# A change to a kernel

A Trainium2 kernel in raw Bass. Each change is traced through the code before it is run; then its result is given, and at the end why.

## The inputs

From the reference program:

~~~python
kernel_name = 'mk_adaln_d2_jaxref_r8_0a8568'
~~~

The reference program's inputs, by name, type and shape:

~~~text
L0_attn_x: float32 [8, 512, 128]
L0_attn_ddlerp_w: float32 [128, 128]
L0_attn_mix_r: float32 [128]
L0_attn_mix_k: float32 [128]
L0_attn_mix_v: float32 [128]
L0_attn_mix_g: float32 [128]
L0_attn_mix_w: float32 [128]
L0_attn_r_w: float32 [128, 128]
L0_attn_k_w: float32 [128, 128]
L0_attn_v_w: float32 [128, 128]
L0_attn_g_w: float32 [128, 128]
L0_attn_w_w: float32 [128, 128]
L0_attn_out_w: float32 [128, 128]
L0_attn_gn_weight: float32 [128]
L0_attn_gn_bias: float32 [128]
L0_ffn_ln_scale: float32 [128]
L0_ffn_ln_bias: float32 [128]
L0_ffn_gate_w: float32 [8, 128]
L0_ffn_Wg: float32 [8, 128, 256]
L0_ffn_Wu: float32 [8, 128, 256]
L0_ffn_Wd: float32 [8, 256, 128]
L0_ffn_sWg: float32 [128, 256]
L0_ffn_sWu: float32 [128, 256]
L0_ffn_sWd: float32 [256, 128]
L0_c: float32 [8, 128]
L0_wmod: float32 [128, 768]
L1_attn_pos_emb: float32 [1024, 128]
L1_attn_global_memory: float32 [1, 64, 128]
L1_attn_conv_w: float32 [128, 128, 4]
L1_attn_conv_b: float32 [128]
L1_attn_gate_w: float32 [256, 128]
L1_attn_gate_b: float32 [128]
L1_attn_out_w: float32 [128, 128]
L1_attn_out_b: float32 [128]
L1_ffn_Wgate: float32 [128, 8]
L1_ffn_bgate: float32 [8]
L1_ffn_W1: float32 [8, 128, 256]
L1_ffn_b1: float32 [8, 256]
L1_ffn_W2: float32 [8, 128, 256]
L1_ffn_b2: float32 [8, 256]
L1_ffn_Wg: float32 [8, 256, 256]
L1_ffn_bg: float32 [8, 256]
L1_ffn_Wl: float32 [8, 256, 256]
L1_ffn_bl: float32 [8, 256]
L1_ffn_W3: float32 [8, 256, 128]
L1_ffn_b3: float32 [8, 128]
L1_c: float32 [8, 128]
L1_wmod: float32 [128, 768]
~~~

## The kernel

This version passes the check below. Parts that the changes do not touch are left out, as marked.

~~~python
from contextlib import ExitStack
import concourse.bass as bass
from concourse import mybir
F32 = mybir.dt.float32
I32 = mybir.dt.int32
U32 = mybir.dt.uint32
ALU = mybir.AluOpType
ACT = mybir.ActivationFunctionType
AX = mybir.AxisListType.X
P = 128
NB, T = 8, 512
NT = T // P
H, DH = 16, 8
E, F = 8, 256
FC = F // P
# ... lines 16 to 18 left out
NHG = H // HG
CAP = NB * T + P
MAXB = 2 * NB * T // P + E
YPAD = 2 * NB * T
ROW = P + 2
HB = 4
PASSES = MAXB // (2 * HB)
L1 = PASSES * 2 * HB
# ... lines 27 to 31 left out
C_ID, C_CEN, C_AVG, C_ONE, C_TRI, C_HEAD, C_IOTA = 0, P, 2 * P, 3 * P, 4 * P, 5 * P, 5 * P + H
C_BASE = C_IOTA + E
C_DST = C_BASE + E
C_BLK = C_DST + 2 * NT
NC = C_BLK + MAXB
W_DD, W_R, W_K, W_V, W_G, W_W, W_O = range(7)
M_GA, M_SB, M_CB, M_GB = range(4)
def build(nc, io):
    nc.disable_value_cache = True
    with ExitStack() as ctx:
        def sb(name, shape, dt=F32):
            return ctx.enter_context(nc.sbuf_tensor(name, shape, dt))
        def sem(name):
            return ctx.enter_context(nc.semaphore(name))
        bank = [ctx.enter_context(nc.psum_tensor(f"bank{i}", [P, 512], F32)) for i in range(8)]
        consts = sb("consts", [P, NC])
        ident, center, avg = consts[:, C_ID:C_ID + P], consts[:, C_CEN:C_CEN + P], consts[:, C_AVG:C_AVG + P]
# ... lines 49 to 52 left out
        b12 = sb("b12", [P, E, 2 * F])
# ... lines 54 to 57 left out
        mrow = sb("mrow", [P, 4, P])
# ... lines 59 to 65 left out
        w0uv = sb("w0uv", [P, E, 2 * F])
        w0d = sb("w0d", [P, E, FC, P])
        w12 = sb("w12", [P, E, 2 * F])
        wgl = sb("wgl", [P, E, FC, 2 * F])
        w1d = sb("w1d", [P, E, FC, P])
        bgl = w0uv
        b3 = w0d[:, 0:4, :, :].rearrange("p a c n -> p (a c) n")
# ... lines 73 to 80 left out
        X = x[:, :, :]
        xh = sb("xh", [P, NT, P])
        hh = sb("hh", [P, 2, T])
        acc, h2T = hh[:, 0, :].rearrange("p (t d) -> p t d", t=NT), hh[:, 1, :]
        pay = sb("pay", [P, 2, NT, ROW])
# ... lines 86 to 95 left out
        oT = w0d_rows[:, 2, :]
# ... lines 97 to 104 left out
        region = sb("region", [P, H, T])
        xm = [region[:, 8 * i:8 * i + 8, :].rearrange("p a (c k) -> p (a c) k", k=2 * P) for i in range(2)]
        yin = rows[:, 6:8, :].rearrange("p a n -> p (a n)").rearrange("p (t k d) -> p t k d", t=NT, k=2)
        mods = region[0:NB, 0:4, :].rearrange("b (l x) n -> b l x n", l=2)[:, :, 0, :].rearrange("b l (k d) -> b l k d", k=4)
# ... lines 109 to 111 left out
        kv, st, rS, pr = (region[:, 2 * i:2 * i + 2, :] for i in range(4))
        late = wgl[:, :, :, :].rearrange("p e c n -> p (e c) n")
        xrs, xvs = (xr, late[:, 0, :]), (xv, late[:, 1, :])
        kSs, decs = (kS, late[:, 2, :]), (dec, late[:, 3, :])
        gss = (gs, late[:, 4, :])
        sq, accS = late[:, 5, :], late[:, 6, :]
        xa, xha, xd, on = (late[:, i, :].rearrange("p (t d) -> p t d", t=NT) for i in range(7, 11))
# ... lines 119 to 125 stand in the diff
        bT = rows[:, 8:10, :].rearrange("p a (c n) -> p (a c) n", c=2)
        bO = rows[:, 10:12, :].rearrange("p a (c n) -> p (a c) n", c=2)
        bG = region[:, 0:2, :].rearrange("p a (c n) -> p (a c) n", c=2)
        bY = region[:, 2:4, :].rearrange("p h (k d) -> p h k d", k=HB)
        bYb = region[:, 4, :].rearrange("p (k d) -> p k d", k=HB)
        gnr = sb("gnr", [P, 3, NT * H])
        owg = sb("owg", [P, P])
        obg = sb("obg", [1, P])
        lg = sb("lg", [P, NT, E])
        srt, ex = sb("srt", [P, NT, E]), sb("ex", [P, NT, E])
        idx = sb("idx", [P, NT, E], U32)
# ... lines 137 to 149 left out
        tab = sb("tab", [1, 2, MAXB], I32)
        padrow = sb("padrow", [1, E], I32)
        vaug = [sb(f"vaug{i}", [P, NT, H, DH + 1]) for i in range(2)]
        gaug = [sb(f"gaug{i}", [P, H, DH + 1]) for i in range(2)]
        eG = hh[:, :, :].rearrange("p a (h k) -> p a h k", h=HG)
        eL = sb("eL", [P, 2, HG, P])[:, :, :, :]
        eS = (eG, eL)
        mx = sb("mx", [P, 4, HG])
        pvn = y1[:, 0:2 * P].rearrange("p (s h c) -> p s h c", s=2, h=H)
        rec = sb("rec", [P, 2, H])
# ... lines 160 to 173 stand in the diff
                assert name in names, name
                self[name] = sem(name)
                return self[name]
        S = Semaphores()
# ... lines 178 to 180 left out
        def bc(ap, n, axis):
            ap = ap.unsqueeze(axis)
            shape = list(ap.shape)
            shape[axis] = n
            return ap.to_broadcast(shape)
        loads = [(consts[:, :], io["consts"]), (vecs[:, :], io["vecs"]), (cT[:, :, :], io["cT"]),
                 (wmod[:, :, :], io["wmod"]), (wa0[:, :, :], io["wa0"]), (gate0[:, :], io["gate0"]),
                 (gatec[:, 1, :], io["gate1"]), (rbias[:, 1, :], io["bgate"].partition_broadcast(P)),
                 (wsh[:, :], io["wsh"]), (wshd[:, :, :], io["wshd"]), (w0uv[:, :, :], io["w0uv"]),
                 (w0d[:, :, :, :], io["w0d"]),
                 (posT[:, :], io["posT"]), (convw[:, :, :], io["convw"]), (gtT[:, G:2 * G], io["gmT"]),
# ... lines 192 to 201 stand in the diff
        SCALE = float(DH) ** -0.5
        NU = NT * 2 * NHG
        STEP_OF, total_steps = {}, 0
# ... lines 205 to 211 left out
        def attention_rows(eng, front, step):
            front(0, 0)
            step(0, 0, True, False, True)
            with eng.Fori(0, NB // 2 - 1) as g:
                step(g * 2 + 1, 1, True, True, True)
# ... lines 217 to 222 stand in the diff
            step(0, 0, True, False, True, False)
            step(1, 1, True, True, True, False)
            step(2, 0, True, True, True, True)
            with eng.Fori(1, NB // 2 - 1) as g:
                step(g * 2 + 1, 1, True, True, True, True)
                step(g * 2 + 2, 0, True, True, True, True)
            step(NB - 1, 1, True, True, False, True)
            step(NB, 0, False, True, False, True)
# ... lines 231 to 236 stand in the diff
                sp.dma_start(dst, src).then_inc(S["load_w"], 16)
            sp.wait_ge(S["mod_done"], MOD_STEPS)
            sp.dma_start(io["mods"].rearrange("l b n -> b l n"), mods.rearrange("b l k d -> b l (k d)")).then_inc(S["mod_st"], 16)
            sp.wait_ge(S["mod_st"], 16)
# ... lines 241 to 263 stand in the diff
                sp.dma_start(xa, one(xsrc, b).squeeze(0)).then_inc(S["load_a"], 16)
            def front(b, p):
                load_a(b)
            def step(i, p, units, prev, nxt, prev2):
                if nxt:
                    sp.wait_ge(S["a_xh1"], i * NT + NT)
                    settled(sp)
                    load_a(i + 1)
                if prev2:
                    sp.dma_start(xd, one(xres, i - 2).squeeze(0)).then_inc(S["load_d"], 16)
                    sp.dma_start(mgd, one(io["mods"][0, :, M_GB * P:(M_GB + 1) * P], i - 2).squeeze(0).partition_broadcast(P)).then_inc(S["load_d"], 16)
                if prev:
                    sp.dma_start(X, one(xsrc, i - 1).squeeze(0)).then_inc(S["load_b0"], 16)
                    sp.dma_start(mrow[:, :, :].rearrange("p k d -> p (k d)"),
                                 one(io["mods"][0, :, :], i - 1).squeeze(0).partition_broadcast(P)).then_inc(S["load_b0"], 16)
                if prev2:
                    sp.wait_ge(S["b_x"], (i - 2) * 2 + 2)
                    settled(sp)
                    sp.dma_start(one(xres, i - 2).squeeze(0), xd).then_inc(S["st_x0"], 16)
                    sp.wait_ge(S["st_x0"], (i - 2) * 16 + 16)
                    settled(sp)
                if prev:
                    sp.wait_ge(S["a_h2"], (i - 1) * 2 + 2)
                    settled(sp)
                    sp.dma_start(one(xres, i - 1).squeeze(0), X).then_inc(S["st_a"], 16)
                    sp.wait_ge(S["st_a"], (i - 1) * 16 + 16)
# ... lines 290 to 295 stand in the diff
            def load_front(b):
                sp.dma_start(xf, one(xres, b).squeeze(0)).then_inc(S["load_f"], 16)
                sp.dma_start(yin, one(yres, b).squeeze(0)).then_inc(S["load_f"], 16)
                sp.dma_start(mgb, one(io["mods"][0, :, M_GB * P:(M_GB + 1) * P], b).squeeze(0).partition_broadcast(P)).then_inc(S["load_f"], 16)
            def store_front(b):
                sp.wait_ge(S["c_x0"], b * 3 + 3)
                settled(sp)
                sp.dma_start(one(xres, b).squeeze(0), xf).then_inc(S["st_xf"], 16)
                sp.wait_ge(S["st_xf"], b * 16 + 16)
                settled(sp)
# ... lines 306 to 308 left out
            def step(i, p, units, prev, nxt):
# ... lines 310 to 313 left out
                if prev:
                    sp.dma_start(X, one(xres, i - 1).squeeze(0)).then_inc(S["load_k"], 16)
                    sp.dma_start(mrow[:, :, :].rearrange("p k d -> p (k d)"),
                                 one(io["mods"][1, :, :], i - 1).squeeze(0).partition_broadcast(P)).then_inc(S["load_k"], 16)
                if nxt:
                    store_front(i + 1)
                if prev:
                    sp.wait_ge(S["c_h2"], (i - 1) * 2 + 2)
                    settled(sp)
                    sp.dma_start(one(xres, i - 1).squeeze(0), X).then_inc(S["st_x1"], 16)
                    sp.wait_ge(S["st_x1"], (i - 1) * 16 + 16)
# ... lines 325 to 344 stand in the diff
            V = nc.vector
            def ln_stats(src, s, b, stats=stats, mv=mv):
                for t in range(NT):
                    V.bn_stats(stats[:, t, :], src[:, t, :]).then_inc(S[s], 1)
                v.wait_ge(S[s], b * 8 + 4)
                settled(v)
# ... lines 351 to 353 left out
            def router(layer, b, eps, half):
# ... lines 355 to 367 left out
                v.wait_ge(S["a_lg" if layer == 0 else "c_lg"], b + 1)
                if layer == 0:
                    v.wait_ge(S["a_rs3"], 2 * b + 2)
                    link(V.tensor_tensor(lg[:, :, :], ps, bc(rstd[:, :], E, 2), ALU.mult))
                    link(V.tensor_tensor(lg[:, :, :], lg[:, :, :], bc(rbias[:, 0, :], NT, 1), ALU.add))
                else:
                    link(V.tensor_tensor(lg[:, :, :], ps, bc(rbias[:, 1, :], NT, 1), ALU.add))
                settled(v)
                for t in range(NT):
                    link(V.max(srt[:, t, :], lg[:, t, :]), wait=t == NT - 1)
# ... lines 378 to 391 stand in the diff
                link(V.tensor_scalar(rsm[:, 1, :], rsm[:, 1, :], 1.0, None, ALU.add))
                link(V.reciprocal(rsm[:, 2, :], rsm[:, 1, :]))
                link(V.tensor_tensor(rsm[:, 3, :], rsm[:, 2, :], ex[:, :, 1], ALU.mult))
                link(V.tensor_copy(pay[:, :, :, P].rearrange("p k t -> p k t"), rsm[:, 2:4, :]))
            def place(layer, b):
                s = S["q_f"]
                n = [0]
                def link(ins):
                    n[0] += 1
                    ins.then_inc(s, 1)
                    v.wait_ge(s, (b + layer * NB) * Q_STEPS + n[0])
# ... lines 403 to 413 left out
                link(V.tensor_reduce(slotf[:, :, :].rearrange("p k t -> p (k t)"), oh[:, :, :, :].rearrange("p k t e -> p (k t) e"),
                                     axis=AX, op=ALU.add))
# ... lines 416 to 420 left out
            def tables(layer):
# ... lines 422 to 427 left out
                blk = consts[0:1, C_BLK:C_BLK + MAXB]
# ... lines 429 to 448 left out
            def experts(l):
                def m(x):
                    return S["m_" + x]
                def first(h):
                    for k in range(HB):
                        n = g * 2 * HB + h * HB + k
                        if l == 1:
                            v.wait_ge(m("up"), n + 1)
                            V.tensor_tensor(bS[:, k, :], bank[k][:, :], b12[:, bass.ds(ex_of[h][k], 1), :].squeeze(1), ALU.add).then_inc(m("s"), 1)
                            v.wait_ge(m("s"), n - L1 + 1)
                            V.tensor_tensor(bZ[:, k, :], bS[:, k, 0:F], bS[:, k, F:2 * F], ALU.mult).then_inc(m("z"), 1)
                        else:
                            v.wait_ge(m("g"), n + 1)
                            V.tensor_tensor(bZ[:, k, :], bG[:, k, :], bank[k][:, F:2 * F], ALU.mult).then_inc(m("z"), 1)
                def second(h):
                    for k in range(HB + 1):
                        n = g * 2 * HB + h * HB + k
                        if k < HB:
                            v.wait_ge(m("dn"), n - L1 + 1)
                            V.tensor_tensor(bS[:, k, :], bank[k][:, :], bgl[:, bass.ds(ex_of[h][k], 1), :].squeeze(1), ALU.add).then_inc(m("s2"), 1)
# ... lines 469 to 471 left out
                def last(h):
                    for k in range(HB):
                        n = g * 2 * HB + h * HB + k
                        v.wait_ge(m("out"), g * 2 * HB + (h + 1) * HB)
# ... lines 476 to 497 stand in the diff
                V.tensor_tensor(y, y, bc(gate, NT, 1), ALU.mult).then_inc(S[sem_], 1)
                v.wait_ge(S[sem_], 3 * b + 2)
                V.tensor_tensor(X, X, y, ALU.add).then_inc(S[sem_], 1)
                v.wait_ge(S[sem_], 3 * b + 3)
# ... lines 502 to 510 left out
            for i, w in enumerate((W_R, W_V)):
                for j in range(DH):
                    src = wa0[:, w, :].rearrange("p (h c) -> p h c", c=DH)[:, :, j]
# ... lines 514 to 564 left out
            def gate(b, p):
                v.wait_ge(S["a_tg"], b + 1)
                V.scalar_tensor_tensor(out=gss[p], in0=tg, scalar=1.0, in1=bank[2][:, :], op0=ALU.add,
                                       op1=ALU.mult).then_inc(S["a_gs"], 1)
# ... lines 569 to 608 left out
                V.tensor_tensor(h2, xh[:, :, :], bc(mrow[:, M_CB, :], NT, 1), ALU.mult).then_inc(S["a_h2"], 1)
                v.wait_ge(S["a_h2"], 2 * b + 1)
                V.tensor_tensor(h2, h2, bc(mrow[:, M_SB, :], NT, 1), ALU.add).then_inc(S["a_h2"], 1)
# ... lines 612 to 615 left out
                V.tensor_tensor(a_sb[:, c, :], s_sb[:, c, :], bank[(1, 5)[c]][:, :], ALU.mult).then_inc(S["b_a"], 1)
# ... lines 617 to 622 left out
                V.tensor_tensor(xd, xd, acc, ALU.add).then_inc(S["b_x"], 1)
# ... lines 624 to 688 left out
            def unit_max(b, u):
                src = (u // NHG) % 2
# ... lines 691 to 697 left out
            def less_max(b, u, first):
                src = (u // NHG) % 2
# ... lines 700 to 702 left out
                last = max(w for w in range(-NU, u) if (w % NU // NHG) % 2 == src and w % 2 == u % 2)
# ... lines 704 to 780 left out
            V.memset(eL, 0.0).then_inc(S["prep_v"], 1)
            v.wait_ge(S["prep_v"], 31)
# ... lines 783 to 793 stand in the diff
            def ln_scale(s_stats, s_rs, b, veps=veps, mv=mv, rstd=rstd):
                p.wait_ge(S[s_stats], 8 * b + 8)
                settled(p)
# ... lines 797 to 806 left out
            def scatter(l, b, k):
                if k == 0:
                    p.wait_ge(S["a_h2" if l == 0 else "c_h2"], 2 * b + 2)
                    p.wait_ge(S["q_f"], (b + l * NB) * Q_STEPS + Q_STEPS)
                else:
                    p.wait_ge(S["copied"], b + l * NB + 1)
# ... lines 813 to 830 stand in the diff
                ln_scale("a_st1", "a_rs1", b, vepsf, mvf, rstdf)
                normalise("a_xh1", b, xha, xa, mvf, rstdf)
            def decay(b, p_):
                p.wait_ge(S["a_tz"], b + 1)
                settled(p)
                G_.tensor_scalar(decs[p_], decs[p_], 1.0, DECAY, ALU.add, ALU.mult).then_inc(S["a_dec"], 1)
            def received(b, j, first):
# ... lines 838 to 915 left out
        def _(a):
            A = nc.scalar
# ... lines 918 to 961 left out
            def step(i, p, units, prev, nxt, prev2):
                n, b, c, q = i + 1, i - 1, i - 2, 1 - p
                for t in range(TICKS):
# ... lines 965 to 968 left out
                    if nxt:
# ... lines 970 to 976 left out
                            decay(n, q)
                        if t == 13:
# ... lines 979 to 986 stand in the diff
                    if prev:
                        if t == 7:
                            a.wait_ge(S["a_onT"], b + 1)
                            A.activation(y1, bank[5][:, :], ACT.Identity, scale=gnv[:, 0:1], bias=gnv[:, 1:2]).then_inc(S["a_y1"], 1)
                        if t == 14:
                            second_copy(0, b)
                            a.wait_ge(S["a_h2p"], b + 1)
                            A.activation(h2T, bank[5][:, :], ACT.Copy).then_inc(S["a_h2T"], 1)
            recurrent_rows(a, front, step)
            def experts(l):
                def m(x):
                    return S["m_" + x]
                def num(h, k):
# ... lines 1000 to 1006 stand in the diff
                def gate(h, k):
                    if l == 0:
                        a.wait_ge(m("up"), num(h, k) + 1)
                        A.activation(bG[:, k, :], bank[k][:, 0:F], ACT.Silu).then_inc(m("g"), 1)
                    else:
                        a.wait_ge(m("s2"), num(h, k) - L1 + 1)
                        A.activation(bG[:, k, :], bS[:, k, 0:F], ACT.Silu).then_inc(m("g"), 1)
                def weigh(h, k):
                    if l == 0:
                        a.wait_ge(m("out"), num(h, HB - 1) + 1)
                    else:
                        a.wait_ge(m("yb"), num(h, k) - L1 + 2)
                    src = bank[7][:, k * P:(k + 1) * P] if l == 0 else bYb[:, k, :]
# ... lines 1020 to 1058 stand in the diff
                A.activation(xTs[p], bank[2][:, :], ACT.Identity, scale=col(1, 1, b), bias=col(1, 0, b)).then_inc(S["c_hT"], 1)
            def compressed(b):
                a.wait_ge(S["c_conv"], b + 1)
                A.activation(gtT[:, 0:G], bank[2][:, 0:G], ACT.Identity, bias=vec(V_CONVB)).then_inc(S["c_comp"], 1)
            def local_values(b, p):
                a.wait_ge(S["c_va_t"], b + 1)
                A.activation(vaug[p][:, :, :, 0:DH].rearrange("p t h c -> p (t h) c"),
                             bank[2][:, :].rearrange("p (a c) -> p a c", c=DH), ACT.Copy).then_inc(S["c_va"], 1)
            def global_values(b, p):
                a.wait_ge(S["c_gaug_t"], b + 1)
                A.activation(gaug[p][:, :, 0:DH], bank[2][:, 0:P].rearrange("p (h c) -> p h c", c=DH), ACT.Copy).then_inc(S["c_gaug"], 1)
            def exps(b, u):
                src = (u // NHG) % 2
# ... lines 1072 to 1094 left out
            def step(i, p, units, prev, nxt):
                b, q = i - 1, 1 - p
                for u in range(NU):
# ... lines 1098 to 1116 left out
                    if prev:
                        if u == 18:
                            gate_tanh(b)
                        if u == 27:
                            second_copy(1, b)
                        if u == 28:
# ... lines 1123 to 1130 stand in the diff
        def _(t_):
            M = nc.tensor.matmul
            def tile(i):
                return slice(i * P, (i + 1) * P)
            def transposes(out_bank, src):
                for t in range(NT):
                    ins = nc.tensor.transpose(out_bank[:, tile(t)], src[:, t, :], ident)
# ... lines 1138 to 1182 left out
            def gate(b):
                mixed(b, bank[2], W_G, 1, "a_g")
# ... lines 1185 to 1207 left out
            def up(b, c):
                M(bank[(0, 2)[c]][:, :], wsh[:, tile(c)], h2T, start=True, stop=True)
                M(bank[(1, 5)[c]][:, :], wsh[:, F + c * P:F + (c + 1) * P], h2T, start=True, stop=True).then_inc(S["b_uv"], 1)
            def step(i, p, units, prev, nxt, prev2):
                a, b, c, q = i + 1, i - 1, i - 2, 1 - p
                for t in range(TICKS):
# ... lines 1214 to 1249 left out
                    if prev:
# ... lines 1251 to 1253 left out
                        if t == 9:
                            t_.wait_ge(S["a_owg"], b + 1)
                            t_.wait_ge(S["a_y"], b + 1)
                            if prev2:
                                t_.wait_ge(S["b_x"], 2 * c + 1)
                            project(bank[6], y1, 0).then_inc(S["a_proj"], 1)
                        if t == 14:
                            t_.wait_ge(S["a_h2"], 2 * b + 2)
                            transposes(bank[5], h2).then_inc(S["a_h2p"], 1)
            recurrent_rows(t_, front, step)
            def experts(l):
                def m(x):
                    return S["m_" + x]
# ... lines 1267 to 1285 stand in the diff
                    if k >= 2:
                        t_.wait_ge(m(s_free), n - 1)
                    for c in range(FC):
                        ins = nc.tensor.transpose(bank[5 + k % 2][:, tile(c)], src[:, k, tile(c)], ident)
                    ins.then_inc(m(s_out), 1)
                def second(h, k):
                    t_.wait_ge(m("zT"), num(h, k) + 1)
                    for c in range(FC):
                        ins = M(bank[k][:, :], bT[:, k, tile(c)], wgl[:, bass.ds(ex_of[h][k], 1), c, :].squeeze(1), start=c == 0, stop=c == FC - 1)
                    ins.then_inc(m("dn"), 1)
                def out(h, k):
                    t_.wait_ge(m("zT" if l == 0 else "oT"), num(h, k) - l * L1 + 1)
                    if k == 0:
                        t_.wait_ge(m("y" if l == 0 else "yb"), num(h, 0) - l * L1 + 1)
                    w = w0d if l == 0 else w1d
                    for c in range(FC):
# ... lines 1302 to 1330 stand in the diff
                            turn(h, 0, bO, "o", "to", "oT")
                            turn(h, 1, bO, "o", "to", "oT")
                            out(h, 0)
                            turn(h, 2, bO, "o", "to", "oT")
                            out(h, 1)
# ... lines 1336 to 1349 stand in the diff
                transposes(bank[2], xhf).then_inc(S["c_tr"], 1)
            def compress(b, p):
                t_.wait_ge(S["c_xT"], b + 1)
                for k in range(4):
                    ins = M(bank[2][:, 0:G], convw[:, k, :], xTs[p][:, k:4 * G:4], start=k == 0, stop=k == 3)
# ... lines 1355 to 1363 left out
            def scores(b, p, u, first):
                t, src, hg = u // (2 * NHG), (u // NHG) % 2, u % NHG
                last = max(w for w in range(-NU, u) if score_bank(w) == score_bank(u))
# ... lines 1367 to 1378 left out
            def turn(b, u, first):
                src = (u // NHG) % 2
                t_.wait_ge(S["c_exp"], steps(b, u))
                if u >= 2 or not first:
                    t_.wait_ge(S["c_ev"], b * NU + u - 1)
                for h in range(HG):
                    ins = nc.tensor.transpose(bank[3 + u % 2][:, tile(h)], eS[src][:, u % 2, h, :], ident)
                ins.then_inc(S["c_tr2"], 1)
            def values(b, p, u):
                t, src, hg = u // (2 * NHG), (u // NHG) % 2, u % NHG
# ... lines 1389 to 1458 left out
def kernel(**inputs):
# ... lines 1460 to 1464 left out
    ins = {}
# ... lines 1466 to 1486 left out
    pad = np.zeros((2 * E * P, ROW), np.float32)
# ... lines 1488 to 1506 left out
    io = {n: nc.dram_tensor("in_" + n, a.shape, F32, kind="ExternalInput").ap() for n, a in ins.items()}
    io["out"] = nc.dram_tensor("out_x", (NB, T, P), F32, kind="ExternalOutput").ap()
    io["xres"] = nc.dram_tensor("xres", (NB, T, P), F32, kind="Internal").ap()
    io["mods"] = nc.dram_tensor("mods", (2, NB, 4 * P), F32, kind="Internal").ap()
    io["slots"] = nc.dram_tensor("slots", (E * CAP + E * P, ROW), F32, kind="Internal").ap()
    io["y"] = nc.dram_tensor("y", (YPAD + 2 * E * P, P), F32, kind="Internal").ap()
# ... lines 1513 to 1515 left out
~~~

## The check

Each version is built for the chip and then run in the instruction-level simulator with its race detector on. The run must end, and the outputs must be finite and agree with the reference within bounds. A version can fail by a data race, a semaphore race, a deadlock, NaN or inf, wrong values, a read of memory that it has not written, or a refusal by the build. The simulator fills memory that was never written with NaN and refuses most reads of bytes that still belong to an earlier tile. The race detector takes semaphore waits and drains, with what follows from them, as order. Queue order serves between TensorE's matmuls and transposes, except in the row-tile case below; on another engine it does not order a compute instruction's write after an earlier compute instruction's read, whatever the distance. It also counts as data races, when nothing orders them, two engines on one PSUM bank and 32-partition quadrant, reads included; two matmuls from different row tiles of one tiling mode into one bank and quadrant; and two Pool instructions in which different Q7 cores both read or both write the same 16 partitions, the cores being counted from each operand's start partition. A wait on an engine's compute instruction covers its earlier compute instructions. Most reads of SBUF or PSUM bytes last written under another tensor's name are refused, padding included.

## Change 1, to the kernel above

~~~diff
--- before.py
+++ after.py
@@ -119,7 +119,8 @@
         mgd = late[:, 11, 0:P]
         s_sb = late[:, 12:14, :]
         a_sb = late[:, 14:16, :]
-        xin = sb("xin", [P, 2, HB, ROW])
+        xins = (sb("xin", [P, 2, HB, ROW])[:, :, :, :],
+                region[:, 5:8, :].rearrange("p a n -> p (a n)")[:, 0:2 * HB * ROW].rearrange("p (h k n) -> p h k n", h=2, k=HB))
         bxT = rows[:, 0:2, :]
         bS = rows[:, 2:6, :]
         bZ = rows[:, 6:8, :].rearrange("p a (c n) -> p (a c) n", c=2)
@@ -160,14 +161,15 @@
         names = ("settled prep_q load_w load_x stored silu_c mod_mm mod_ev mod_done mod_st load_m prep_p prep_v small_mm small_ev "
                  "a_st1 a_rs1 a_xh1 a_tr a_hT a_d a_dd a_t1 a_t2 a_e a_A a_B a_xr a_xv a_k a_kS a_z a_tz a_dec a_g "
                  "a_tg a_gs a_vrep a_rrep a_kv a_scan a_rS a_pr a_acc a_sq a_gn a_on a_onT a_y1 a_owg a_y a_proj a_x "
-                 "a_st2 a_rs2 a_xh2 a_h2 a_st3 a_rs3 a_h2p a_h2T a_lg r0 r0d r0x "
-                 "b_uv b_su b_a b_y b_acc b_x load_xr load_y load_ym c_x0 st_x0 st_x1 st_xf load_f load_k load_a load_b0 load_d st_a a_ac f_x pad load_b "
-                 "m_tab q_m q_p q_f sc0 sc1 pay_free copied "
+                 "a_st2 a_rs2 a_xh2 a_h2 a_st3 a_rs3 a_h2p a_h2T a_lg r0 r_sorted r_exp "
+                 "b_uv b_su b_a b_y b_acc b_x c_x0 st_x0 st_x1 st_xf load_f load_k load_a load_b0 load_d st_a a_ac f_x pad load_b "
+                 "m_tab q_m q_p q_f scattered pay_free copied "
                  "c_st1 c_rs1 c_xh1 c_tr c_hT c_xT c_conv c_comp c_gaug_t c_gaug c_gm c_xm c_va_t c_va "
                  "c_S c_mx c_sub c_exp c_tr2 c_ev c_pv c_rec c_nrm c_ntr c_nev c_gate c_tm c_dl c_mix c_oT c_owg "
                  "c_proj c_x c_st2 c_rs2 c_xh2 c_h2p c_h2T c_lg r1 r1d r1x r1t r1w "
                  "c_h2").split()
         M_NAMES = "ldA ldB scA scB tin xT up s z tz zT dn s2 g o to oT out yb y".split()
+        names += [f"load_y{b}" for b in range(NB // 2)]
         names += ["m_" + n for n in M_NAMES]
         class Semaphores(dict):
             def __missing__(self, name):
@@ -192,10 +194,13 @@
                  (gwT[:, :, :], io["gwT"]), (wo1[:, :], io["wo1"]), (outb[:, :], io["outb"]),
                  (w12[:, :, :], io["w12"]), (w1d[:, :, :, :], io["w1d"]),
                  (io["slots"][E * CAP:E * CAP + E * P, :], io["padrows"][E * P:2 * E * P, :])]
-        late_loads = [(b12[:, :, :], io["b12"]), (bgl[:, :, :], io["bgl"]), (b3, io["b3"])]
+        LOADS_B = 5
         rows_of = lambda ap: ap.rearrange("b (t p) d -> b p t d", p=P)
         xsrc, xres = rows_of(io["x"]), rows_of(io["xres"])
         yres = io["y"][0:YPAD, :].rearrange("(b t p k) d -> b p t k d", b=NB, t=NT, k=2)
+        xall = region[:, NB:2 * NB, :].rearrange("p b (t d) -> p b t d", t=NT)
+        gball = w0d[:, 4:8, :, :].rearrange("p a c n -> p (a c) n")
+        yall = wgl[:, :, :, :].rearrange("p b c (t d) -> p b (c t d)", d=P).rearrange("p b (t k d) -> p b t k d", t=NT, k=2)
         xout = io["out"].rearrange("b (t p) d -> b p t d", p=P)
         SCAT = 2 * NT * 16
         TAB_STEPS, Q_STEPS, MOD_STEPS = 17, 12, 6
@@ -217,6 +222,14 @@
                 step(g * 2 + 2, 0, True, True, True)
             step(NB - 1, 1, True, True, False)
             step(NB, 0, False, True, False)
+        def passes(eng, l, body):
+            with eng.Fori(0, PASSES // 2) as i:
+                body(i * 2 + l * PASSES, 0, False)
+                body(i * 2 + (l * PASSES + 1), 1, False)
+            body((l + 1) * PASSES - 1, 0, True)
+        def blk(ap, l, g, h, k):
+            n = (g - l * PASSES) * 2 * HB + h * HB + k
+            return ap[:, n:n + 1] if isinstance(n, int) else ap[:, bass.ds(n, 1)]
         TICKS = 2 * DH
         def recurrent_rows(eng, front, step):
             front(0, 0)
@@ -231,6 +244,9 @@
             step(NB + 1, 1, False, False, False, True)
         def settled(eng):
             eng.sem_inc(S["settled"], 1)
+        def pad_rows(eng, e):
+            r = eng.value_load(padrow[0:1, e:e + 1], min_val=e * CAP, max_val=e * CAP + NB * T)
+            eng.dma_start(io["slots"][bass.ds(r, P), :], io["padrows"][e * P:(e + 1) * P, :]).then_inc(S["pad"], 16)
         @block.sync
         def _(sp):
             for dst, src in loads:
@@ -241,23 +257,30 @@
             def load_mods(l, b):
                 sp.dma_start(mrow[:, :, :].rearrange("p k d -> p (k d)"),
                              io["mods"][l, bass.ds(b, 1), :].squeeze(0).partition_broadcast(P)).then_inc(S["load_m"], 16)
-            def blocks(l):
+            def blocks(l, then=()):
                 sp.wait_ge(S["m_tab"], (l + 1) * TAB_STEPS)
-                sp.wait_ge(S[f"sc{l}"], NB * SCAT)
-                for e in range(E):
-                    r = sp.value_load(padrow[0:1, e:e + 1], min_val=e * CAP, max_val=e * CAP + NB * T)
-                    sp.dma_start(io["slots"][bass.ds(r, P), :], io["padrows"][e * P:(e + 1) * P, :]).then_inc(S["pad"], 16)
+                sp.wait_ge(S["scattered"], (l + 1) * NB * SCAT)
+                for e in range(E // 2):
+                    pad_rows(sp, e)
                 sp.wait_ge(S["pad"], (l + 1) * E * 16)
-                def load_half(h, block_of):
+                def load_half(g, p, h):
                     for k in range(HB):
-                        r = sp.value_load(tab[0:1, 0, block_of(h * HB + k)], min_val=0, max_val=E * CAP + (E - 1) * P)
-                        sp.dma_start(xin[:, h, k, :], io["slots"][bass.ds(r, P), :]).then_inc(S["m_ld" + "AB"[h]], 16)
-                for h in range(2):
-                    load_half(h, lambda i: slice(i, i + 1))
-                with sp.Fori(l * PASSES + 1, (l + 1) * PASSES) as g:
+                        r = sp.value_load(blk(tab[0:1, 0, :], l, g, h, k), min_val=0, max_val=E * CAP + (E - 1) * P)
+                        sp.dma_start(xins[p][:, h, k, :], io["slots"][bass.ds(r, P), :]).then_inc(S["m_ld" + "AB"[h]], 16)
+                def load_next(g, p):
                     for h in range(2):
-                        sp.wait_ge(S["m_sc" + "AB"[h]], g * 16 * HB)
-                        load_half(h, lambda i: bass.ds((g - l * PASSES) * 2 * HB + i, 1))
+                        sp.wait_ge(S["m_sc" + "AB"[h]], (g - 1) * 16 * HB)
+                        settled(sp)
+                        load_half(g, p, h)
+                for p in range(2):
+                    for h in range(2):
+                        load_half(l * PASSES + p, p, h)
+                for dst, src in then:
+                    sp.dma_start(dst, src).then_inc(S["load_b"], 16)
+                with sp.Fori(1, PASSES // 2) as i:
+                    load_next(i * 2 + l * PASSES, 0)
+                    load_next(i * 2 + (l * PASSES + 1), 1)
+                load_next((l + 1) * PASSES - 1, 0)
             def one(ap, b):
                 return ap[b:b + 1] if isinstance(b, int) else ap[bass.ds(b, 1)]
             def load_a(b):
@@ -290,6 +313,7 @@
                     settled(sp)
             recurrent_rows(sp, front, step)
             sp.dma_start(wgl[:, :, :, :], io["wgl"]).then_inc(S["load_b"], 16)
+            sp.dma_start(b12[:, :, :], io["b12"].partition_broadcast(P)).then_inc(S["load_b"], 16)
             blocks(0)
             for half in "AB":
                 sp.wait_ge(S["m_sc" + half], PASSES * 16 * HB)
@@ -325,20 +349,17 @@
                     settled(sp)
             attention_rows(sp, front, step)
             sp.wait_ge(S["q_f"], 2 * NB * Q_STEPS)
-            for dst, src in late_loads:
-                sp.dma_start(dst, src.partition_broadcast(P)).then_inc(S["load_b"], 16)
-            blocks(1)
+            blocks(1, [(bgl[:, :, :], io["bgl"].partition_broadcast(P)), (b3, io["b3"].partition_broadcast(P)),
+                       (gball, io["mods"][1, :, M_GB * P:(M_GB + 1) * P].partition_broadcast(P))]
+                      + [(xall[:, b, :, :], xres[b]) for b in range(NB)])
             for half in "AB":
                 sp.wait_ge(S["m_sc" + half], 2 * PASSES * 16 * HB)
-            sp.sem_inc(S["stored"], 16)
-            with sp.Fori(0, NB) as b:
-                sp.wait_ge(S["stored"], b * 16 + 16)
-                sp.dma_start(X, xres[bass.ds(b, 1), :, :, :].squeeze(0)).then_inc(S["load_xr"], 16)
-                sp.dma_start(yin, yres[bass.ds(b, 1), :, :, :, :].squeeze(0)).then_inc(S["load_y"], 16)
-                load_mods(1, b)
+            for b in range(NB):
+                sp.dma_start(yall[:, b, :, :, :], yres[b]).then_inc(S[f"load_y{b // 2}"], 16)
+            for b in range(NB):
                 sp.wait_ge(S["f_x"], b * 3 + 3)
-                sp.dma_start(xout[bass.ds(b, 1), :, :, :].squeeze(0), X).then_inc(S["stored"], 16)
-            sp.wait_ge(S["stored"], NB * 16 + 16)
+                sp.dma_start(xout[b], xall[:, b, :, :]).then_inc(S["stored"], 16)
+            sp.wait_ge(S["stored"], NB * 16)
         Xf = X.rearrange("p t d -> p (t d)")
         @block.vector
         def _(v):
@@ -378,14 +399,14 @@
                 settled(v)
                 for t in range(NT):
                     link(V.max_index(idx[:, t, :], srt[:, t, :], lg[:, t, :]), wait=t == NT - 1)
-                V.tensor_tensor(ex[:, :, :], srt[:, :, :], bc(srt[:, :, 0], E, 2), ALU.subtract).then_inc(S[f"r{layer}d"], 1)
+                V.tensor_tensor(ex[:, :, :], srt[:, :, :], bc(srt[:, :, 0], E, 2), ALU.subtract).then_inc(S["r_sorted"], 1)
                 link(V.tensor_copy(idxf[:, :, :], idx[:, :, :]))
                 for k in range(2):
                     link(V.tensor_tensor(oh[:, k, :, :], bc(iota, NT, 1), bc(idxf[:, :, k], E, 2), ALU.is_equal))
                 V.tensor_tensor(msum[:, :, :], oh[:, 0, :, :], oh[:, 1, :, :], ALU.add).then_inc(S["q_m"], 1)
                 assert n[0] == R_STEPS[layer] - 6, n[0]
             def weights(layer, b, eps, link):
-                v.wait_ge(S[f"r{layer}x"], b + 1)
+                v.wait_ge(S["r_exp"], b + layer * NB + 1)
                 link(V.tensor_reduce(rsm[:, 0, :], ex[:, :, :], axis=AX, op=ALU.add))
                 link(V.scalar_tensor_tensor(out=rsm[:, 1, :], in0=rsm[:, 0, :], scalar=eps, in1=ex[:, :, 1],
                                             op0=ALU.mult, op1=ALU.add))
@@ -476,22 +497,26 @@
                         V.tensor_tensor(bYb[:, k, :], bank[7][:, k * P:(k + 1) * P], b3[:, bass.ds(ex_of[h][k], 1), :].squeeze(1), ALU.add).then_inc(m("yb"), 1)
                 v.wait_ge(m("tab"), (l + 1) * TAB_STEPS)
                 if l == 1:
-                    v.wait_ge(S["load_b"], 16 * len(late_loads) + 16)
+                    v.wait_ge(S["load_b"], 16 * (LOADS_B + NB))
                     v.sem_inc(m("yb"), 1)
-                with v.Fori(l * PASSES, (l + 1) * PASSES) as g:
-                    ex_of = [[v.value_load(tab[0:1, 1, bass.ds((g - l * PASSES) * 2 * HB + h * HB + k, 1)], min_val=0, max_val=E - 1)
-                              for k in range(HB)] for h in range(2)] if l else None
-                    for h in range(2):
-                        if l == 0:
-                            first(h)
-                    if l == 1:
+                def body(g_, p, last_):
+                    nonlocal g, ex_of
+                    g = g_
+                    if l == 0:
+                        first(0)
+                        first(1)
+                    else:
+                        ex_of = [[v.value_load(blk(tab[0:1, 1, :], l, g, h, k), min_val=0, max_val=E - 1)
+                                  for k in range(HB)] for h in range(2)]
                         first(0)
                         second(0)
                         first(1)
                         last(0)
                         second(1)
                         last(1)
-            def add_experts(b, sem_, X, gate):
+                g = ex_of = None
+                passes(v, l, body)
+            def add_experts(b, sem_, X, gate, yin=yin):
                 y = yin[:, :, 0, :]
                 V.tensor_tensor(y, y, yin[:, :, 1, :], ALU.add).then_inc(S[sem_], 1)
                 v.wait_ge(S[sem_], 3 * b + 1)
@@ -783,11 +808,9 @@
             attention_rows(v, front, step)
             tables(1)
             experts(1)
-            with v.Fori(0, NB) as b:
-                v.wait_ge(S["load_xr"], 16 * b + 16)
-                v.wait_ge(S["load_y"], 16 * b + 16)
-                v.wait_ge(S["load_m"], 16 * b + 16)
-                add_experts(b, "f_x", X, mrow[:, M_GB, :])
+            for b in range(NB):
+                v.wait_ge(S[f"load_y{b // 2}"], 32)
+                add_experts(b, "f_x", xall[:, b, :, :], gball[:, b, :], yall[:, b, :, :, :])
         @block.gpsimd
         def _(p):
             G_ = nc.gpsimd
@@ -813,18 +836,19 @@
                 settled(p)
                 for t in range(NT):
                     p.indirect_dma_start(io["slots"], bass.IndirectOffsetOnAxis(ap=slot[:, k, t:t + 1], axis=0),
-                                         pay[:, k, t, :], None).then_inc(S[f"sc{l}"], 16)
+                                         pay[:, k, t, :], None).then_inc(S["scattered"], 16)
             def scattered(l, b):
-                p.wait_ge(S[f"sc{l}"], b * SCAT + SCAT)
+                p.wait_ge(S["scattered"], (b + l * NB) * SCAT + SCAT)
                 p.sem_inc(S["pay_free"], 1)
             def results(l):
-                with p.Fori(l * PASSES, (l + 1) * PASSES) as g:
+                def body(g, par, last):
                     for h, half in enumerate("AB"):
                         for k in range(HB):
                             p.wait_ge(S["m_y"], g * 2 * HB + h * HB + k + 2)
                             settled(p)
-                            p.indirect_dma_start(io["y"], bass.IndirectOffsetOnAxis(ap=xin[:, h, k, P + 1:P + 2].bitcast(U32), axis=0),
+                            p.indirect_dma_start(io["y"], bass.IndirectOffsetOnAxis(ap=xins[par][:, h, k, P + 1:P + 2].bitcast(U32), axis=0),
                                                  bY[:, h, k, :], None).then_inc(S["m_sc" + half], 16)
+                passes(p, l, body)
             p.wait_ge(S["mod_done"], MOD_STEPS)
             p.sem_inc(S["pay_free"], 1)
             def norm_first(b):
@@ -979,8 +1003,8 @@
                             gate_tanh(n)
                     if prev2:
                         if t == 1:
-                            a.wait_ge(S["r0d"], c + 1)
-                            A.activation(ex[:, :, :], ex[:, :, :], ACT.Exp).then_inc(S["r0x"], 1)
+                            a.wait_ge(S["r_sorted"], c + 1)
+                            A.activation(ex[:, :, :], ex[:, :, :], ACT.Exp).then_inc(S["r_exp"], 1)
                             for k in range(FC):
                                 a.wait_ge(S["b_uv"], c * FC + k + 1)
                                 A.activation(s_sb[:, k, :], bank[(0, 2)[k]][:, :], ACT.Silu).then_inc(S["b_su"], 1)
@@ -1000,7 +1024,7 @@
                     return g * 2 * HB + h * HB + k
                 def inputs_T(h):
                     a.wait_ge(m("tin"), 2 * g + h + 1)
-                    A.activation(bxT[:, h, :], bank[4][:, :], ACT.Copy).then_inc(m("xT"), 1)
+                    A.activation(bxT[:, h % 2, :], bank[4][:, :], ACT.Copy).then_inc(m("xT"), 1)
                 def turned(h, k, s_in, s_out):
                     a.wait_ge(m(s_in), num(h, k) + 1 - (L1 if s_in == "to" else 0))
                     A.activation(bT[:, k, :], bank[5 + k % 2][:, 0:2 * P], ACT.Copy).then_inc(m(s_out), 1)
@@ -1020,39 +1044,56 @@
                     A.activation(bY[:, h, k, :], src, ACT.Copy, scale=xin[:, h, k, P:P + 1]).then_inc(m("y"), 1)
                 if l == 0:
                     a.sem_inc(m("y"), 1)
-                with a.Fori(l * PASSES, (l + 1) * PASSES) as g:
+                def gates(*hk):
+                    for h, k in hk:
+                        gate(h, k)
+                def weighs(h):
+                    for k in range(HB):
+                        weigh(h, k)
+                def z_T(*hk):
+                    for h, k in hk:
+                        turned(h, k, "tz", "zT")
+                def body(g_, p, last):
+                    nonlocal g, xin
+                    g, xin = g_, xins[p]
                     if l == 0:
-                        for h in range(2):
-                            inputs_T(h)
-                            for k in range(HB):
-                                gate(h, k)
-                                if k >= 2:
-                                    turned(h, k - 2, "tz", "zT")
-                            for k in range(HB - 2, HB):
-                                turned(h, k, "tz", "zT")
-                            for k in range(HB):
-                                weigh(h, k)
+                        gates((0, 0), (0, 1), (0, 2), (0, 3))
+                        inputs_T(1)
+                        z_T((0, 0), (0, 1), (0, 2))
+                        gate(1, 0)
+                        z_T((0, 3))
+                        gates((1, 1), (1, 2), (1, 3))
+                        weighs(0)
+                        if not last:
+                            inputs_T(2)
+                        z_T((1, 0), (1, 1), (1, 2), (1, 3))
+                        weighs(1)
                     else:
                         def middle(h):
-                            turned(h, 0, "tz", "zT")
-                            turned(h, 1, "tz", "zT")
+                            z_T((h, 0), (h, 1))
                             gate(h, 0)
-                            turned(h, 2, "tz", "zT")
+                            z_T((h, 2))
                             gate(h, 1)
-                            turned(h, 3, "tz", "zT")
-                            gate(h, 2)
-                            gate(h, 3)
+                            z_T((h, 3))
+                            gates((h, 2), (h, 3))
                         def end(h):
                             for k in range(HB):
                                 turned(h, k, "to", "oT")
-                            for k in range(HB):
-                                weigh(h, k)
-                        inputs_T(0)
+                            weighs(h)
                         inputs_T(1)
                         middle(0)
                         end(0)
                         middle(1)
+                        if not last:
+                            inputs_T(2)
                         end(1)
+                a.wait_ge(S["m_tab"], (l + 1) * TAB_STEPS)
+                a.wait_ge(S["scattered"], (l + 1) * NB * SCAT)
+                for e in range(E // 2, E):
+                    pad_rows(a, e)
+                g, xin = l * PASSES, None
+                inputs_T(0)
+                passes(a, l, body)
             experts(0)
             def modulate_front(b, p):
                 a.wait_ge(S["c_tr"], b + 1)
@@ -1123,8 +1164,8 @@
                             a.wait_ge(S["c_h2p"], b + 1)
                             A.activation(h2T1, bank[2][:, :], ACT.Copy).then_inc(S["c_h2T"], 1)
                         if u == 30:
-                            a.wait_ge(S["r1d"], b + 1)
-                            A.activation(ex[:, :, :], ex[:, :, :], ACT.Exp).then_inc(S["r1x"], 1)
+                            a.wait_ge(S["r_sorted"], b + NB + 1)
+                            A.activation(ex[:, :, :], ex[:, :, :], ACT.Exp).then_inc(S["r_exp"], 1)
             attention_rows(a, front, step)
             experts(1)
         @block.tensor
@@ -1267,19 +1308,21 @@
                 def num(h, k):
                     return g * 2 * HB + h * HB + k
                 def inputs_T(h):
-                    t_.wait_ge(m(("ldA", "ldB")[h]), (g + 1) * 16 * HB)
+                    g_, x_ = g + h // 2, xins[par ^ (h // 2)]
+                    t_.wait_ge(m(("ldA", "ldB")[h % 2]), (g_ + 1) * 16 * HB)
                     for k in range(HB):
-                        ins = nc.tensor.transpose(bank[4][:, tile(k)], xin[:, h, k, 0:P], ident)
+                        ins = nc.tensor.transpose(bank[4][:, tile(k)], x_[:, h % 2, k, 0:P], ident)
                     ins.then_inc(m("tin"), 1)
-                def up(h):
-                    t_.wait_ge(m("xT"), 2 * g + h + 1)
-                    for k in range(HB):
-                        w = (w0uv if l == 0 else w12)[:, bass.ds(ex_of[h][k], 1), :].squeeze(1)
-                        if h and l == 0:
-                            t_.wait_ge(m("z"), num(h, k) - HB + 1)
-                        if h and l == 1:
-                            t_.wait_ge(m("s2"), num(h, k) - L1 - HB + 1)
-                        M(bank[k][:, :], bxT[:, h, tile(k)], w, start=True, stop=True).then_inc(m("up"), 1)
+                def up(h, k):
+                    if k == 0:
+                        ex_of[h] = [t_.value_load(blk(tab[0:1, 1, :], l, g, h, k), min_val=0, max_val=E - 1) for k in range(HB)]
+                        t_.wait_ge(m("xT"), 2 * g + h + 1)
+                    w = (w0uv if l == 0 else w12)[:, bass.ds(ex_of[h][k], 1), :].squeeze(1)
+                    if h and l == 0:
+                        t_.wait_ge(m("z"), num(h, k) - HB + 1)
+                    if h and l == 1:
+                        t_.wait_ge(m("s2"), num(h, k) - L1 - HB + 1)
+                    M(bank[k][:, :], bxT[:, h, tile(k)], w, start=True, stop=True).then_inc(m("up"), 1)
                 def turn(h, k, src, s_in, s_out, s_free):
                     n = num(h, k) - (L1 if s_in == "o" else 0)
                     t_.wait_ge(m(s_in), n + 1)
@@ -1302,29 +1345,45 @@
                         ins = M(bank[7][:, tile(k)], bT[:, k, tile(c)], w[:, bass.ds(ex_of[h][k], 1), c, :].squeeze(1), start=c == 0, stop=c == FC - 1)
                     ins.then_inc(m("out"), 1)
                 t_.wait_ge(S["m_tab"], (l + 1) * TAB_STEPS)
-                with t_.Fori(l * PASSES, (l + 1) * PASSES) as g:
-                    ex_of = [[t_.value_load(tab[0:1, 1, bass.ds((g - l * PASSES) * 2 * HB + h * HB + k, 1)], min_val=0, max_val=E - 1)
-                              for k in range(HB)] for h in range(2)]
+                def ups(h):
+                    for k in range(HB):
+                        up(h, k)
+                def z_turn(*hk):
+                    for h, k in hk:
+                        turn(h, k, bZ, "z", "tz", "zT")
+                def body(g_, p, last):
+                    nonlocal g, par
+                    g, par = g_, p
                     if l == 0:
-                        for h in range(2):
-                            inputs_T(h)
-                            up(h)
-                            turn(h, 0, bZ, "z", "tz", "zT")
-                            turn(h, 1, bZ, "z", "tz", "zT")
-                            out(h, 0)
-                            turn(h, 2, bZ, "z", "tz", "zT")
-                            out(h, 1)
-                            turn(h, 3, bZ, "z", "tz", "zT")
-                            out(h, 2)
-                            out(h, 3)
+                        ups(0)
+                        inputs_T(1)
+                        z_turn((0, 0), (0, 1))
+                        out(0, 0)
+                        z_turn((0, 2))
+                        up(1, 0)
+                        out(0, 1)
+                        z_turn((0, 3))
+                        up(1, 1)
+                        out(0, 2)
+                        up(1, 2)
+                        out(0, 3)
+                        up(1, 3)
+                        if not last:
+                            inputs_T(2)
+                        z_turn((1, 0), (1, 1))
+                        out(1, 0)
+                        z_turn((1, 2))
+                        out(1, 1)
+                        z_turn((1, 3))
+                        out(1, 2)
+                        out(1, 3)
                     else:
                         def middle(h):
-                            turn(h, 0, bZ, "z", "tz", "zT")
-                            turn(h, 1, bZ, "z", "tz", "zT")
+                            z_turn((h, 0), (h, 1))
                             second(h, 0)
-                            turn(h, 2, bZ, "z", "tz", "zT")
+                            z_turn((h, 2))
                             second(h, 1)
-                            turn(h, 3, bZ, "z", "tz", "zT")
+                            z_turn((h, 3))
                             second(h, 2)
                             second(h, 3)
                         def end(h):
@@ -1336,14 +1395,18 @@
                             turn(h, 3, bO, "o", "to", "oT")
                             out(h, 2)
                             out(h, 3)
-                        inputs_T(0)
-                        up(0)
+                        ups(0)
                         inputs_T(1)
                         middle(0)
-                        up(1)
+                        ups(1)
                         end(0)
                         middle(1)
+                        if not last:
+                            inputs_T(2)
                         end(1)
+                g, par, ex_of = l * PASSES, 0, [None, None]
+                inputs_T(0)
+                passes(t_, l, body)
             experts(0)
             def front_T(b):
                 t_.wait_ge(S["c_xh1"], 4 * b + 4)
~~~

### Trace

1. Hunks in order.
 - xin becomes `xins`: slot 0 is the old buffer, slot 1 is `region[:, 5:8, :]`.
 - Names: r0d/r0x, load_xr, load_y, load_ym, sc0 and sc1 go; r_sorted, r_exp, scattered and load_y0..3 come.
 - `LOADS_B`, `xall` (region rows 8:16), `gball` (w0d 4:8) and `yall` (wgl) come.
 - `passes` and `blk` give a loop unrolled by two plus a last pass; `pad_rows` is shared by two queues.
 - `blocks` preloads two passes and reloads a slot through `load_next`.
 - b12 loads before layer 0's experts; the other late loads are passed as `then`.
 - The final phase uses resident xall, gball and yall.
 - Router semaphores merge over both layers.
 - Vector, Pool, Scalar and Tensor expert bodies take a parity. Layer 0 interleaves its halves, and both layers fetch the next pass's inputs early.

2. Sizes. MAXB = 2·8·512/128 + 8 = 72, so PASSES = 9 and L1 = 72. `passes` gives g = 0..7 from four trips, then 8 with parity 0; layer 1 starts at 9, parity 0 again. Slot 1 needs 2·4·130 = 1040 of 1536 elements. bG, bY and bYb hold rows 0:2, 2:4 and 4, so there is no overlap. yall is 8·1024 = 8192 elements, exactly wgl's 8·2·512. gball is 8 rows of 128, beside b3.

3. Does load_b add up? wgl, b12, bgl, b3 and gball make 5, plus 8 xall loads: 13·16 = 208, the waited `16 * (LOADS_B + NB)`. It is a total, so any completion order serves.

4. Pads: SP issues four, the Activation queue four, and SP waits `(l + 1) * E * 16`, again a total. Each issuer first waits m_tab and `scattered` at `(l + 1) * NB * SCAT` = 1024, then 2048. These close.

5. Can layer 0's new interleave block itself? PE: ups(0), inputs_T(1), turns (0,0) and (0,1), out(0,0), turn (0,2), up(1,0). ACT: four gates, inputs_T(1), zT for 0..2, gate(1,0). turn (0,2) needs zT(0,0), which ACT gives before gate(1,0). up(1,0) needs z(0,0), already waited by turn (0,0). Then ACT's z_T((0,3)) needs turn (0,3), which PE reaches after out(0,1). weighs(0) needs out(0,3), with up(1,1) and up(1,2) already issued. There is no cycle.

6. Bank reuse in that order. Bank 5 at turn (1,0): z(1,0) needs gate(1,0), which ACT issues after zT(0,2), its last reader. Bank 6 at turn (1,1): gate(1,1) follows zT(0,3). Bank 4 at inputs_T(2): up(1,0) already waited xT of half 1. Bank 7 at out(1,0): the wait on y covers weighs(0). All four hold.

7. How are the loads counted? SP, with nothing between:
`for p in range(2): for h in range(2): load_half(l * PASSES + p, p, h)`.
Each half issues four DMAs with `.then_inc(S["m_ld" + "AB"[h]], 16)`. Thus m_ldA gets 4·16 = 64 from pass 0 into slot 0, and another 64 from pass 1 into slot 1, eight DMAs in flight together. The consumer on PE is `t_.wait_ge(m(("ldA", "ldB")[h % 2]), (g_ + 1) * 16 * HB)`, for g_ = 0 a wait on 64.
Is 64 reached only by pass 0's four? The Trainium skill's DMA page says completion is not FIFO per issuing engine, and warns that DMAs in flight sharing one semaphore can fill an earlier one's count; it asks for one semaphore per in-flight slot. SP has no wait between the two passes' loads. The value 64 can therefore be made up partly of pass 1's increments, and PE may transpose slot 0 before its last block lands. In the old code pass 1's loads were issued only after `wait_ge(m_sc, g * 64)`, which could not be met until pass 0 had been loaded and consumed; that wait kept counts apart. It is gone for the second slot.

8. Middle trip: for local g = 2, SP waits `(g - 1) * 16 * HB` = 64 on m_scA and loads into slot 0. Pass 1's A loads may still be in flight, since only pass 0's scatters were required, so the wait for 128 can be met partly by pass 2's increments. The last trip, g = 8, behaves alike against pass 7.

9. The same question for m_scA itself. Pool's `results` waits only m_y before each indirect DMA, with no wait on earlier scatters. The scatters of pass 0 and pass 1 can be in flight together on m_scA, so SP's wait for 64 can be met by a mix. Slot 0, whose column P+1 holds scatter indices, could then be overwritten early. This is a second instance of the same fault.

10. bY has one copy: `A.activation(bY[:, h, k, :], src, ACT.Copy, ...)` writes it and Pool's scatter reads it. What orders pass 1's write after pass 0's scatter read? weigh waits only m_out or m_yb. The old order came through the load: scatters of g−1, then load g, then transposes, then weigh. Now pass 1 is loaded with no scatter wait, and pass g waits only for g−2. Neither ACT, PE nor Vector waits on m_sc in the printed bodies. ACT's rewrite of bY in pass 1 is therefore unordered with pass 0's scatter: a data race, met one pass later than step 7.

11. Remaining places. load_y{b//2} takes two loads and is waited at 32, a total per pair. yall overwrites wgl after both m_sc halves reach 2·9·64 = 1152, when all second() matmuls are done. r_sorted and r_exp count 8 per layer with matching offsets. `f_x` counts 3b+3 as before. No fault was found there.

12. Weighing: steps 7 to 9 show waits that increments of two passes can meet, present on every schedule from the first wait on m_ldA. Step 10's data race on bY follows in pass 1. The first failure is expected to be a semaphore race on the load counters, with a data race on bY as the alternative.

Verdict before the run: it fails with a semaphore race (chance of passing: 6 in 100).

### Result

The version failed with a semaphore race.

~~~text
SemaphoreRace: SP (I-545) increments semaphore 116:m_ldA from 64 to 80 and is not ordered after PE (I-19472)'s wait for it >= 64, which can be met by SP (I-433) (incremented it to 16), SP (I-447) (incremented it to 32), SP (I-461) (incremented it to 48), SP (I-475) (incremented it to 64) and also by SP (I-447) (incremented it to 32), SP (I-461) (incremented it to 48), SP (I-475) (incremented it to 64) and this update: on hardware the wait may pass after either.
~~~

## Trying a fix

Step 7: SP (I-545), pass 1's first A load, raises m_ldA from 64 to 80 beside the four pass 0 loads that PE (I-19472) counts. Each pass's loads must follow the previous pass's completion; steps 8 to 10 need the same on reloads, m_sc and bY.

~~~diff
--- before.py
+++ after.py
@@ -271,8 +271,12 @@
                     for h in range(2):
                         sp.wait_ge(S["m_sc" + "AB"[h]], (g - 1) * 16 * HB)
+                        sp.wait_ge(S["m_ld" + "AB"[h]], g * 16 * HB)
                         settled(sp)
                         load_half(g, p, h)
                 for p in range(2):
                     for h in range(2):
+                        if p:
+                            sp.wait_ge(S["m_ld" + "AB"[h]], (l * PASSES + p) * 16 * HB)
+                            settled(sp)
                         load_half(l * PASSES + p, p, h)
                 for dst, src in then:
@@ -1049,4 +1053,5 @@
                         gate(h, k)
                 def weighs(h):
+                    a.wait_ge(m("sc" + "AB"[h]), g * 16 * HB)
                     for k in range(HB):
                         weigh(h, k)
~~~

Pass g's loads now follow all increments up to g * 64, so PE's waits count one pass each. ACT's wait puts bY's rewrite, and through m_y the next scatters, after the previous pass's scatters, which keeps SP's m_sc waits exact. No cycle is visible: pass g needs only scatters of g - 1. The remaining risk is a hidden fault in the reused region, w0d or wgl rows, or in left-out waits on the merged semaphores. Chance of passing: 77 in 100.

The patched version passed the check.

The run confirms that the patched version passes in the simulator; it was not run on a chip. The patch cures the fault, though "Each pass's loads must follow the previous pass's completion" is too strong: a counter per slot would also serve. "pass g needs only scatters of g - 1" leaves out SP's load waits. Same-half loads of successive passes no longer overlap, nor does ACT's weighing of a half overlap the preceding pass's scatters of that half. No hunk was tested alone.

## Why change 1 failed

The rule is in the Trainium skill's DMA page: one semaphore per in-flight slot, because DMAs do not complete in issue order. A shared counter also serves where a later pass's increments are ordered after those that the wait counts, or after the wait itself. The old loop had that order from `sp.wait_ge(S["m_sc" + "AB"[h]], g * 16 * HB)` before each further load. A chip would be harmed: PE could transpose a block of `xins[0]` not yet landed. The skill's DMA page reports such stale reads on trn2.

The trace in hindsight. Step 7 decided it, and it holds. Recounted: 72 blocks, 9 passes, 208 on load_b, 1024 and 2048 on scattered, 1040 of 1536 elements, 1152 on each of m_scA and m_scB. Step 8's later trips and step 9's mixed m_scA are the same fault elsewhere; the message does not name them, and no run showed them. The patched version orders the later loads by a second wait in `load_next`. Step 10's unordered rewrite of bY was not shown by a run either. The wait at the head of `weighs` orders it, and with it the next scatters: they follow `m_y`, which ACT raises after that wait, so step 9 needs no wait on Pool. Step 5 traced only layer 0's interleave; the patched version leaves both layers' order of work alone, and it ended in the simulator.

To carry over. When a single buffer becomes two slots and loads for both are issued ahead, check whether the load, free-slot and output counters still allow only one slot's DMAs in flight at each wait for less than the total of those in flight; otherwise each slot needs its own semaphore, or the later slot's DMAs a wait for the earlier count or an order after the consumer's wait, and output staging buffers need their own ordering.
